# Edge-filtered graph message passing with gated layer normalisation and neighbour means

A Trainium2 kernel in raw Bass, and a series of changes to it. Each change is traced through the code, then its result is given.

The kernel computes edge messages in 196 groups of four 128-edge tiles and scatters them into `s_rows` sorted by `src` block, giving 832 tiles for 49 node blocks. `load_messages` then streams those tiles back through `s_buf` in pieces, GpSimd turns each tile's `src` lane into a one-hot matrix in `hot`, and the tensor engine's `aggregate` multiplies one-hots by messages into four PSUM banks. The scalar engine's `keep` copies five record columns into `rec`, while the vector engine's `take_out` adds each finished bank to the node rows and clears the bank, and the engine then normalises. Gating, a second normalisation and two further edge means follow. It is written in raw form: the order between engines, and nearly all order between dependent instructions of one engine, comes from a semaphore such as `agg_mm`, `hotp_done`, `slot_free`, `summed` or `rec_kept`.

## The inputs

The reference program's inputs, by name, type and shape:

~~~text
x: float32 [6250, 256]
src: int32 [100000]
dst: int32 [100000]
edge_weight: float32 [100000]
L0_gnn_centers: float32 [64]
L0_gnn_widths: float32 [64]
L0_gnn_rbf_w1: float32 [64, 64]
L0_gnn_rbf_b1: float32 [64]
L0_gnn_rbf_w2: float32 [64, 64]
L0_gnn_rbf_b2: float32 [64]
L0_gnn_filt_w1: float32 [64, 256]
L0_gnn_filt_b1: float32 [256]
L0_gnn_filt_w2: float32 [256, 256]
L0_gnn_filt_b2: float32 [256]
L0_gnn_filt_w3: float32 [256, 256]
L0_gnn_filt_b3: float32 [256]
L0_gnn_node_w: float32 [256, 256]
L0_gnn_node_b: float32 [256]
L0_gnn_ln_g: float32 [256]
L0_gnn_ln_b: float32 [256]
L0_gnn_gate_w: float32 [256, 256]
L0_gnn_gate_b: float32 [256]
~~~

## The kernel

This version passes the check below. Parts that the changes do not touch are left out, as marked.

~~~python
import math
from contextlib import ExitStack
import concourse.bass as bass
import concourse.mybir as mybir
P = 128
N = 6250
H = 256
HALF = H // 2
R = 64
NB = -(-N // P)
NP = NB * P
E = 100000
GT = 4
EC = -(-E // (P * 16)) * 16
G0 = EC // GT
TAIL = NB - 1
ST = EC + TAIL
SR = ST + NB
assert ST % 16 == 0 and G0 % 4 == 0
G1 = ST // GT
CT = 16
SC = ST // CT
PT = 8
PC = ST // PT
PAD_NODE = NP - 1
RF = 5
RW = H + RF
DW = HALF + 2
CB = 7
CHUNKS = NB // CB
ACW = HALF + 1
GW = GT * P // 2
NB2 = 2 * NB
CUTOFF = 10.0
EPS_W = 1e-5
EPS_LN = 1e-5
VB = 4
SLOTS = 4
BY_ACT = 0
RSQRT = 0x5F3759DF
ROUND = 1.5 * 2.0 ** 23
def build(nc, x, xT, src, dst, wgt, wrow, cols, rows, ln_gb, w1, w2T, f1, f2, f3, node_w, gate_w, out):
    f32, bf16, i32 = mybir.dt.float32, mybir.dt.bfloat16, mybir.dt.int32
    ALU, ACT, AX = mybir.AluOpType, mybir.ActivationFunctionType, mybir.AxisListType
    y_rows = nc.dram_tensor("y_rows", (NP, H), f32).ap()
    x1_half = nc.dram_tensor("x1_half", (NP, HALF), f32).ap()
    s_rows = nc.dram_tensor("s_rows", (SR * P, RW), f32).ap()
    d_rows = nc.dram_tensor("d_rows", ((SR + ST) * P, DW), f32).ap()
    SPARE = SR * P
    env_row = nc.dram_tensor("env_row", (1, EC * P), f32).ap()
    with ExitStack() as ctx:
        def sb(name, shape, dt=f32):
            return ctx.enter_context(nc.sbuf_tensor(name, shape, dt))
        def sem(name):
            return ctx.enter_context(nc.semaphore(name))
        lane = sb("lane", [P, P])
        ident = sb("ident", [P, P])
        before = sb("before", [P, P])
        ones = sb("ones", [P, P])
        ident_b = sb("ident_b", [P, P], bf16)
        before_b = sb("before_b", [P, P], bf16)
# ... lines 62 to 83 left out
        TROW = (0, 32, 64)
        TB = (7, 4)
        WIDTH = (H, ACW, ACW)
# ... lines 87 to 107 left out
        AW = 28200
        arena = sb("arena", [P, AW])
        at = 0
        def take(*shape, dt=f32, base=None):
            nonlocal at
            n = math.prod(shape)
            w = n if dt is not bf16 else n // 2
            v = arena[:, at:at + w]
            at += w
            assert at <= AW, at
            if dt is not f32:
                v = v.bitcast(dt)
            if len(shape) == 2:
                v = v.rearrange("p (a b) -> p a b", a=shape[0])
            if len(shape) == 3:
                v = v.rearrange("p (a b c) -> p a b c", a=shape[0], b=shape[1])
            return v
        natrec = take(EC, 4)
        blk2 = take(EC, 2)
        gath = [take(GT, H) for _ in range(4)]
        msg = [take(GT, RW) for _ in range(4)]
        de = [take(2, GW) for _ in range(4)]
        sq = take(GW)
        th = [take(GW) for _ in range(2)]
        up1 = take(GW)
        rcp = take(GW)
        rbf = [take(GW) for _ in range(2)]
        s1 = [take(GW) for _ in range(2)]
        s2 = take(2, GT * P)
        s3 = take(2, GT * P)
        hot_r = [take(GT, NB2, dt=bf16) for _ in range(2)]
        prod = take(GT, NB2)
        wt = take(EC)
        key = [take(EC).bitcast(i32) for _ in range(2)]
        at = 0
        s_buf = [take(PT, RW) for _ in range(4)]
        hot = [take(GT, P) for _ in range(4)]
        apart = [take(GT, P) for _ in range(2)]
        node_at = at
        resid = take(NB * H)
        h_c = [resid[:, c * CB * H:(c + 1) * CB * H] for c in range(CHUNKS)]
        at = 0
        tr_c, gate_c = [take(CB * H) for _ in range(2)], [take(CB * H) for _ in range(2)]
        assert at <= node_at
        at = node_at + NB * H
        spare_at, unused = take(ST), take(ST)
        at = 0
        acc = [take(NB * ACW) for _ in range(2)]
        d_buf = [take(CT, DW) for _ in range(2)]
        drow = [take(GT, DW) for _ in range(4)]
        hot_b = [take(GT, P, dt=bf16) for _ in range(2)]
# ... lines 159 to 168 left out
        def early(n):
            nonlocal at2
            at2 += n
            assert at2 <= NB * H
            return agg[:, at2 - n:at2]
        xt_c = [early(CB * H).rearrange("p (k n) -> p k n", k=2) for _ in range(2)]
        y_c = [early(CB * H).rearrange("p (j n) -> p j n", j=CB) for _ in range(2)]
        wr, ea, eb = early(EC), early(EC), early(EC)
        tile_no = early(ST)
        reached = early(ST)[0:NB, :].bitcast(bf16).rearrange("p (f t) -> p f t", f=2)
        rec_flat = rec[:, :, :].rearrange("p a b -> p (a b)")
# ... lines 180 to 191 left out
        hot_a, hot_c = take(EC // 16, 8, 16, dt=bf16), take(8, EC, dt=bf16)
        assert at <= EC * 6 + 4 * GT * H + 4 * GT * RW + 4 * 2 * GW + 9 * GW + 4 * GT * P
        ps = ctx.enter_context(nc.psum_tensor("ps", [P, 8, 512], f32))
        row_in, edges_in, first_in, rows_in, weights_in = (
# ... lines 196 to 206 left out
        tiles_set, starts_mm, reached_set, table_mm, table_set = (
            sem("tiles_set"), sem("starts_mm"), sem("reached_set"), sem("table_mm"), sem("table_set"))
        y_mm, y_evac = sem("y_mm"), sem("y_evac")
        xt_in = [sem(f"xt_in{b}") for b in range(2)]
        y_out = [sem(f"y_out{b}") for b in range(2)]
        bases_set = sem("bases_set")
        hot_done, rank_mm, prod_done, rank_done = sem("hot_done"), sem("rank_mm"), sem("prod_done"), sem("rank_done")
        de_in = [sem(f"de_in{b}") for b in range(4)]
        squared, tanh_done, rbf_done, rbf_chain = sem("squared"), sem("tanh_done"), sem("rbf_done"), sem("rbf_chain")
        l1_mm, l23_mm, l4_mm, l5_mm = sem("l1_mm"), sem("l23_mm"), sem("l4_mm"), sem("l5_mm")
        s1_done, s2_done, s3_done = sem("s1_done"), sem("s2_done"), sem("s3_done")
        idx_staged, rec_staged = sem("idx_staged"), sem("rec_staged")
        gathered = [sem(f"gathered{b}") for b in range(4)]
        msg_done, opened, biased = sem("msg_done"), sem("opened"), sem("biased")
        scattered = [sem(f"scattered{b}") for b in range(4)]
        s_in = [sem(f"s_in{b}") for b in range(4)]
        rec_kept = sem("rec_kept")
        banks_open = sem("banks_open")
        apart_set, hots_done, hotp_done, agg_mm = sem("apart_set"), sem("hots_done"), sem("hotp_done"), sem("agg_mm")
        summed, slot_free = sem("summed"), sem("slot_free")
        x1_set, x1_out = sem("x1_set"), sem("x1_out")
        x_in = sem("x_in")
        nv = sem("nv")
        normed = sem("normed")
        tr_mm, tr_evac, gate_mm, gate_evac = (
            sem("tr_mm"), sem("tr_evac"), sem("gate_mm"), sem("gate_evac"))
        hotb_done, turned_mm, hott_done, spread_mm, scaled_b = (
            sem("hotb_done"), sem("turned_mm"), sem("hott_done"), sem("spread_mm"), sem("scaled_b"))
        spares = sem("spares")
        drow_set, staged_b = sem("drow_set"), sem("staged_b")
        scattered_d = [sem(f"scattered_d{b}") for b in range(4)]
# ... lines 238 to 251 left out
        xT_v = xT.rearrange("(k p) (c n) -> c p k n", p=P, c=CHUNKS)
        s_v = s_rows.rearrange("(t p) f -> p t f", p=P)
        d_v = d_rows.rearrange("(t p) f -> p t f", p=P)
        def hold(eng, s, value):
            eng.wait_ge(s, value)
            eng.sem_inc(carrier)
        def fixed(g):
            return isinstance(g, int)
        def loop(eng, body, n, turns, head, tail):
            for g in range(head):
                body(g, g // turns, g % turns)
            with eng.Fori(head // turns, (n - tail) // turns) as i:
                for b in range(turns):
                    body(turns * i + b, i, b)
            for g in range(n - tail, n):
                body(g, g // turns, g % turns)
        def by_block(t):
            return t.rearrange("p (j n) -> p j n", j=CB)
        def slot_uses(n, b):
            return (n + 1 - b) // 2
        def ahead(g, k):
            return not fixed(g) or g + k < G0
        def places_of(engine, row, g, width):
            return nc.values_load_multi_w_load_instructions(
                table[TROW[row]:TROW[row] + 1, bass.ds(g * GT, GT)], [engine],
                min_val=0, max_val=(NB - 1) * width,
                skip_runtime_bounds_check_because="a count of at most NB block starts, less one, and the "
                                                  "first block starts at tile 0")[1]
        n_weights = 12
        @block.sync
        def _(sp):
# ... lines 283 to 299 left out
            def y_step(c):
                sp.wait_ge(y_evac, 4 * c + 4)
                sp.dma_start(y_v[c], y_c[c % 2]).then_inc(y_out[c % 2], 16)
                if c + 2 < CHUNKS:
                    sp.dma_start(xt_c[c % 2], xT_v[c + 2]).then_inc(xt_in[c % 2], 16)
# ... lines 305 to 308 left out
            def fill_numbers(f, lo, n, most):
                return nc.values_load_multi_w_load_instructions(
                    fill[0:1, f, bass.ds(lo, n)], [mybir.EngineType.SP], min_val=0, max_val=most,
                    skip_runtime_bounds_check_because="the tiles of all blocks together are at most ST")[1]
            def blank_ends(lo, hi):
                for j in range(lo, hi, GT):
                    for r in fill_numbers(0, j, min(GT, hi - j), ST - 1):
                        sp.dma_start(s_v[:, bass.ds(r, 1), :], tpl_s[:, None, :]).then_inc(fill_out, 16)
            def blank_rest(i):
                r = fill_numbers(1, i, 1, ST - 1)[0]
                sp.dma_start(d_v[:, bass.ds(r, 1), :], tpl_d[:, None, :]).then_inc(tail_out, 16)
                for f, v, tpl in ((0, s_v, tpl_s), (1, d_v, tpl_d)):
                    r = fill_numbers(f, NB, 1, ST)[0]
                    sp.dma_start(v[:, bass.ds(r + i, 1), :], tpl[:, None, :]).then_inc(tail_out, 16)
            def load_de(g, q, b):
                if not (fixed(g) and g < 4):
                    sp.wait_ge(rbf_done, g - 3)
                for f, row in ((0, wrow), (1, env_row)):
                    for h in range(2):
                        sp.dma_start(de[b][h * R:(h + 1) * R, f, :],
                                     row[0:1, bass.ds(g * (GT * P) + h * GW, GW)].to_broadcast([R, GW])
                                     ).then_inc(de_in[b], 16)
            y_step(2)
# ... lines 332 to 345 left out
            for g in range(4, 8):
                load_de(g, 1, g % 4)
            for b in range(2):
                sp.wait_ge(y_out[b], 16 * slot_uses(CHUNKS, b))
            sp.wait_ge(table_mm, 2)
            sp.dma_start(agg_n[:, 0:2, :], x_n[:, 0:2, :]).then_inc(x_in, 16)
            with sp.Fori(2, G0 // 4) as i:
                for b in range(4):
                    load_de(4 * i + b, i, b)
                blank_rest(i)
                sp.dma_start(agg_n[:, bass.ds(i, 1), :], x_n[:, bass.ds(i, 1), :]).then_inc(x_in, 16)
            for b in range(4):
                sp.wait_ge(scattered[b], 16 * GT * (G0 // 4))
            sp.wait_ge(tail_out, 16 * 3 * NB)
            def load_messages(c, q, b):
                if not (fixed(c) and c < 4):
                    hold(sp, agg_mm, PT * c - 3 * PT + 1)
                    sp.wait_ge(rec_kept, c - 3)
                sp.dma_start(s_buf[b], s_v[:, bass.ds(c * PT, PT), :]).then_inc(s_in[b], 16)
            def x1_store(c):
                sp.wait_ge(x1_set, c + 1)
                sp.dma_start(x1_v[c], by_block(agg[:, c * CB * H:(c + 1) * CB * H])[:, :, 0:HALF]).then_inc(x1_out, 16)
            loop(sp, load_messages, PC, 4, 4, 0)
            for c in range(CHUNKS):
                x1_store(c)
            for b in range(4):
                sp.wait_ge(scattered_d[b], 16 * GT * (G1 // 4))
            def load_back(c, q, b):
                if not (fixed(c) and c < 2):
                    sp.wait_ge(aggd_mm, 8 * c - 8)
                sp.dma_start(d_buf[b], d_v[:, bass.ds(c * CT, CT), :]).then_inc(d_in[b], 16)
            loop(sp, load_back, SC, 2, 2, 0)
            with sp.Fori(0, CHUNKS) as c:
                sp.wait_ge(last_vector, c + 1)
                sp.wait_ge(last_scalar, c + 1)
                sp.dma_start(out_v[c], agg[:, bass.ds(c * (CB * H), CB * H)].rearrange("p (j n) -> p j n", j=CB)
                             ).then_inc(out_done, 16)
            sp.wait_ge(out_done, 16 * CHUNKS)
        @block.gpsimd
        def _(pool):
            G = nc.gpsimd
            G.iota(lane[:, :], [[1, P]], base=0, channel_multiplier=0,
                   allow_small_or_imprecise_dtypes=True).then_inc(consts, 1)
            G.iota(tile_no, [[1, ST]], base=0, channel_multiplier=0,
                   allow_small_or_imprecise_dtypes=True).then_inc(consts, 1)
            G.memset(ones[:, :], 1.0).then_inc(consts, 1)
            G.memset(ones3[:, :], 1.0).then_inc(consts, 1)
            pool.wait_ge(consts, 4)
            G.affine_select(out=before[:, :], in_=ones[:, :], compare_op=ALU.is_gt, fill=0.0,
                            base=0, pattern=[[1, P]], channel_multiplier=-1).then_inc(consts, 1)
            G.affine_select(out=ident[:, :], in_=ones[:, :], compare_op=ALU.is_equal, fill=0.0,
                            base=0, pattern=[[1, P]], channel_multiplier=-1).then_inc(consts, 1)
            G.iota(mask_i[:, :], [[1, 16]], base=P, channel_multiplier=-1,
                   allow_small_or_imprecise_dtypes=True).then_inc(consts, 1)
            G.affine_select(out=per_b[:, :], in_=ones[:, 0:8], compare_op=ALU.is_ge, fill=0.0,
                            base=0, pattern=[[-16, 8]], channel_multiplier=1).then_inc(consts, 1)
            pool.wait_ge(consts, 8)
# ... lines 403 to 411 left out
            def gather(g, q, b):
                hold(pool, idx_staged, g + 1)
                if not (fixed(g) and g < 4):
                    hold(pool, msg_done, 2 * g - 6)
                for t in range(GT):
                    pool.indirect_dma_start(
                        gath[b][:, t, :], None, y_rows,
                        bass.IndirectOffsetOnAxis(ap=idx[b][:, t:t + 1], axis=0)).then_inc(gathered[b], 16)
            def scatter(g, q, b):
                hold(pool, msg_done, 2 * g + 2)
                hold(pool, rec_staged, 3 * g + 3)
                for t in range(GT):
                    pool.indirect_dma_start(
                        s_rows, bass.IndirectOffsetOnAxis(ap=adr[b][:, t:t + 1], axis=0),
                        msg[b][:, t, :], None).then_inc(scattered[b], 16)
            for g in range(4):
                gather(g, 0, g)
            pool.wait_ge(fill_out, 16 * NB)
            def exchange(g, q, b):
                if ahead(g, 4):
                    scatter(g, q, b)
                    gather(g + 4, q + 1, b)
                else:
                    scatter(g, q, b)
            loop(pool, exchange, G0, 4, 4, 4)
            for b in range(4):
                pool.wait_ge(scattered[b], 16 * GT * (G0 // 4))
            G.iota(spare_at, [[P, ST]], base=0, channel_multiplier=0,
                   allow_small_or_imprecise_dtypes=True).then_inc(spares, 1)
            def one_hot(g, q, b):
                c2, j = b // 2, b % 2
                if j == 0:
                    hold(pool, s_in[c2], 16 * q + 16)
                if not (fixed(g) and g < 4):
                    hold(pool, agg_mm, GT * g - 3 * GT + 1)
                for t in range(BY_ACT, GT):
                    last = G.tensor_scalar(hot[b % 4][:, t, :], lane[:, :], s_buf[c2][:, j * GT + t, H:H + 1],
                                           None, ALU.is_equal)
                last.then_inc(hotp_done, 1)
            loop(pool, one_hot, G1, 8, 8, 0)
            def scatter_back(g, q, b):
                hold(pool, scaled_b, g + 1)
                hold(pool, staged_b, 2 * g + 2)
                for t in range(GT):
                    pool.indirect_dma_start(
                        d_rows, bass.IndirectOffsetOnAxis(ap=adr[b][:, t:t + 1], axis=0),
                        drow[b][:, t, :], None).then_inc(scattered_d[b], 16)
            loop(pool, scatter_back, G1, 4, 4, 0)
            pool.wait_ge(x1_out, 16 * CHUNKS)
            def gather2(g, q, b):
                hold(pool, idx2_staged, g + 1)
                if not (fixed(g) and g < 4):
                    hold(pool, scaled_f, g - 3)
                for t in range(GT):
                    pool.indirect_dma_start(
                        gath2[b][:, t, :], None, x1_half,
                        bass.IndirectOffsetOnAxis(ap=idx[b][:, t:t + 1], axis=0)).then_inc(gathered2[b], 16)
            loop(pool, gather2, G1, 4, 4, 0)
        @block.scalar
        def _(act):
            A = nc.scalar.activation
            act.wait_ge(envelope, 1)
            A(eb, ea, ACT.Sin).then_inc(envelope, 1)
            def y_evacuate(c, b):
                if c >= 2:
                    act.wait_ge(y_out[b], 16 * (c // 2))
                for j in range(4):
                    w = 2 if j < 3 else 1
                    act.wait_ge(y_mm, 4 * c + j + 1)
                    A(y_c[b][:, 2 * j:2 * j + w, :].rearrange("p a b -> p (a b)"),
                      ps[:, j, 0:w * H], ACT.Copy).then_inc(y_evac, 1)
            for c in range(CHUNKS):
                y_evacuate(c, c % 2)
            def radial(g, q, b):
                act.wait_ge(de_in[b], 64 * q + 64)
                if not (fixed(g) and g == 0):
                    act.wait_ge(tanh_done, g)
                A(sq, de[b][:, 0, :], ACT.Square, bias=negc[:, 0:1]).then_inc(squared, 1)
                act.wait_ge(squared, g + 1)
                A(th[b % 2], sq, ACT.Tanh, scale=zscale[:, 0:1]).then_inc(tanh_done, 1)
            def silu1(g, b):
                act.wait_ge(l1_mm, g + 1)
                A(s1[b % 2], ps[:, 0, 0:GW], ACT.Silu, bias=col[:, 2:3]).then_inc(s1_done, 1)
            def silu2(g):
                act.wait_ge(l23_mm, g + 1)
                for m in range(2):
                    A(s2[:, m, :].rearrange("p (h e) -> p h e", h=2),
                      ps[:, 1:3, m * GW:(m + 1) * GW], ACT.Silu, bias=b23[:, m:m + 1]).then_inc(s2_done, 1)
            def silu3(g):
                for m in range(2):
                    act.wait_ge(l4_mm, 2 * g + m + 1)
                    A(s3[:, m, :], ps[:, 3 + m, :], ACT.Silu, bias=col[:, 5 + m:6 + m]).then_inc(s3_done, 1)
            def stage_idx(g, q, b):
                if not (fixed(g) and g < 4):
                    hold(act, gathered[b], 16 * GT * q)
                A(idx[b][:, :], natrec[:, bass.ds(g * GT, GT), 1], ACT.Copy).then_inc(idx_staged, 1)
            def stage_rec(g, q, b):
                if not (fixed(g) and g < 4):
                    hold(act, scattered[b], 16 * GT * q)
                A(msg[b][:, :, H:H + 4], natrec[:, bass.ds(g * GT, GT), :], ACT.Copy).then_inc(rec_staged, 1)
                act.wait_ge(rank_done, g + 1)
                A(msg[b][:, :, H + 4], rank8[b % 2][:, :, 1], ACT.Copy).then_inc(rec_staged, 1)
                A(adr[b][:, :], rank8[b % 2][:, :, 0], ACT.Copy).then_inc(rec_staged, 1)
            def bias_in(g):
                for h in range(2):
                    if fixed(g) and g == 0:
                        act.wait_ge(opened, 1)
                    else:
                        act.wait_ge(msg_done, 2 * g + h - 1)
                    A(ps[:, 5 + h, :], b3[:, :, :].rearrange("p a b -> p (a b)"), ACT.Copy).then_inc(biased, 1)
            def act_group(g, q, b):
                silu2(g)
# ... lines 524 to 528 left out
                    stage_rec(g + 1, q + (b + 1) // 4, (b + 1) % 4)
                    silu1(g + 1, (b + 1) % 4)
                bias_in(g)
                silu3(g)
            act.wait_ge(weights_in, 16 * n_weights)
            act.wait_ge(params_set, 2)
            act.wait_ge(hist_mm, 2)
            act.wait_ge(kept, 4)
            for g in range(4):
                stage_idx(g, 0, g)
            radial(0, 0, 0)
            radial(1, 0, 1)
            stage_rec(0, 0, 0)
            silu1(0, 0)
            loop(act, act_group, G0, 4, 4, 4)
            def keep(c, q, b):
                act.wait_ge(s_in[b], 16 * q + 16)
                A(rec[:, bass.ds(c * PT, PT), :], s_buf[b][:, :, H:H + RF], ACT.Copy).then_inc(rec_kept, 1)
            loop(act, keep, PC, 4, 4, 0)
            act.wait_ge(rec_kept, PC)
            def transposes_out(c):
                if c >= 2:
                    act.wait_ge(gate_mm, 4 * c - 4)
                for j in range(4):
                    w = 4 * P if j < 3 else 2 * P
                    act.wait_ge(tr_mm, 4 * c + j + 1)
                    A(tr_c[c % 2][:, j * 4 * P:j * 4 * P + w], ps[:, j, 0:w], ACT.Copy).then_inc(tr_evac, 1)
            def gates_out(c):
                if c >= 2:
                    act.wait_ge(x1_set, c - 1)
                for j in range(4):
                    w = 2 * H if j < 3 else H
                    act.wait_ge(gate_mm, 4 * c + j + 1)
                    A(gate_c[c % 2][:, j * 2 * H:j * 2 * H + w], ps[:, 4 + j, 0:w], ACT.Tanh,
                      scale=0.5).then_inc(gate_evac, 1)
            act.wait_ge(agg_mm, ST + 1)
            transposes_out(0)
            for c in range(CHUNKS):
# ... lines 567 to 569 left out
            def turned_out(g, b):
                act.wait_ge(turned_mm, g + 1)
                if not (fixed(g) and g < 2):
                    act.wait_ge(spread_mm, g - 1)
                A(hot_t[b % 2], ps[:, b % 2, 0:GT * P // 2].bitcast(bf16), ACT.Copy).then_inc(hott_done, 1)
            def stage_back(g, q, b):
                if not (fixed(g) and g < 4):
                    hold(act, scattered_d[b], 16 * GT * q)
                A(drow[b][:, :, ACW], rec[:, bass.ds(g * GT, GT), 3], ACT.Copy).then_inc(staged_b, 1)
                A(adr[b][:, :], rec[:, bass.ds(g * GT, GT), 4], ACT.Copy).then_inc(staged_b, 1)
            def act_back(g, q, b):
                turned_out(g, b)
                stage_back(g, q, b)
# ... lines 583 to 585 left out
            def stage_idx2(g, q, b):
                if not (fixed(g) and g < 4):
                    hold(act, gathered2[b], 16 * GT * q)
                A(idx[b][:, :], rec[:, bass.ds(g * GT, GT), 1], ACT.Copy).then_inc(idx2_staged, 1)
            def scale_f(g, q, b):
                act.wait_ge(gathered2[b], 16 * GT * q + 16 * GT)
                if not (fixed(g) and g < 2):
                    act.wait_ge(aggf_mm, 2 * g - 2)
                for t in range(GT):
                    last = A(msg2[b % 2][:, t, 0:HALF], gath2[b][:, t, :], ACT.Copy,
                             scale=rec[:, bass.ds(g * GT + t, 1), 2])
                last.then_inc(scaled_f, 1)
            def act_forth(g, q, b):
                if not fixed(g) or g + 3 < G1:
                    stage_idx2(g + 3, q + (b + 3) // 4, (b + 3) % 4)
                scale_f(g, q, b)
# ... lines 602 to 614 left out
        def _(pe):
            mm = nc.tensor.matmul
            def fused():
                pe.wait_ge(weights_in, 16 * n_weights)
                mm(ps[:, 4, 0:H], w2t[:, :], f1s[:, :], start=True, stop=True)
                for m in range(2):
                    last = mm(ps[:, 5, m:m + 1], f1s[:, m * P:(m + 1) * P], col[0:R, 7:8], start=True, stop=True)
                last.then_inc(fused_mm, 1)
# ... lines 623 to 637 left out
            def histogram(f):
                pe.wait_ge(digits_set, f + 1)
                for i in range(EC // 16):
                    last = mm(ps[:, 6, f * P:(f + 1) * P], hot_a[:, i, :, :].rearrange("p a t -> p (a t)"),
                              hot_c[:, :, 16 * i:16 * i + 16], start=(i == 0), stop=(i == EC // 16 - 1))
                last.then_inc(hist_mm, 1)
            def totals(f):
                pe.wait_ge(spread_set, f + 1)
                s = spread[:, :, :].rearrange("p a b -> p (a b)")
                mm(ps[:, TB[f], 0:64], ones[:, :], s, start=True, stop=True)
                mm(ps[0:64, TB[f], 130:131], s, ones[:, 0:1], start=True, stop=True).then_inc(totals_mm, 1)
            def starts_of(f):
                pe.wait_ge(tiles_set, f + 1)
                mm(ps[0:NB, TB[f], 134:135], before[0:NB, 0:NB], ntc[:, f:f + 1], start=True, stop=True
                   ).then_inc(starts_mm, 1)
            def tables(f):
                pe.wait_ge(reached_set, f + 1)
                for k in range(2):
                    last = mm(ps[:, 5 + k, 0:ST // 2], ones_b[0:NB, :],
                              reached[:, f, k * (ST // 2):(k + 1) * (ST // 2)], start=True, stop=True)
                last.then_inc(table_mm, 1)
                if f == 0:
                    pe.wait_ge(table_set, 1)
# ... lines 661 to 677 left out
            def rank_step(g, b, h):
# ... lines 679 to 689 left out
                mm(ps[:, 7, NB2:2 * NB2], ones_b[:, :], cur[:, 2 * h, :],
                   start=False, stop=False, skip_group_check=True).then_inc(rank_mm, 1)
            pe.wait_ge(bases_set, 1)
            mm(ps[:, 7, 0:2 * NB2], ident[:, :],
               offs[:, :, :].rearrange("p a b -> p (a b)")[:, None, :].to_broadcast([P, 2, NB2]),
               start=True, stop=False, skip_group_check=True)
            def layer1(g, b):
                pe.wait_ge(rbf_done, g + 1)
                mm(ps[:, 0, 0:GW], w1d[:, :], rbf[b % 2], start=True, stop=True).then_inc(l1_mm, 1)
            def layer23(g, b):
                pe.wait_ge(s1_done, g + 1)
                for m in range(2):
                    for h in range(2):
                        last = mm(ps[:, 1 + h, m * GW:(m + 1) * GW],
                                  w23[h * R:(h + 1) * R, m * P:(m + 1) * P],
                                  s1[b % 2][h * R:(h + 1) * R, :], start=True, stop=True)
                last.then_inc(l23_mm, 1)
            def layer4(g):
                pe.wait_ge(s2_done, 2 * g + 2)
                for m in range(2):
                    for k in range(2):
                        last = mm(ps[:, 3 + m, :], f2s[:, k, m * P:(m + 1) * P], s2[:, k, :],
                                  start=(k == 0), stop=(k == 1))
                    last.then_inc(l4_mm, 1)
# ... lines 714 to 736 left out
            for h in range(2):
                last = mm(ps[:, 5 + h, :], ident[:, :], f2s[:, :, :].rearrange("p a b -> p (a b)"),
                          start=True, stop=False, skip_group_check=True)
            last.then_inc(opened, 1)
            layer1(0, 0)
            for g in range(2):
                for h in range(2):
                    rank_step(g, g, h)
            loop(pe, pe_group, G0, 4, 4, 4)
            layer5(G0 - 1)
            pe.wait_ge(msg_done, 2 * G0)
            pe.wait_ge(prod_done, 2 * G0)
            for k in range(SLOTS):
                last = mm(ps[:, 4 + k, 0:H], ident[:, :], f2s[:, 0, :], start=True, stop=False, skip_group_check=True)
            last.then_inc(banks_open, 1)
            slots = ps[:, 4:4 + SLOTS, :].rearrange("p a b -> p (a b)")
            def aggregate(g, q, b):
                at = nc.values_load_multi_w_load_instructions(
                    slot_of[0:1, bass.ds(g * GT, GT)], [mybir.EngineType.PE], min_val=0, max_val=(SLOTS - 1) * 512,
                    skip_runtime_bounds_check_because="a number's last two bits, times 512")[1]
                block_no = pe.value_load(slot_of[32:33, bass.ds(g * GT + GT - 1, 1)], min_val=1, max_val=NB)
                pe.wait_ge(slot_free, block_no)
                pe.wait_ge(hotp_done, g + 1)
                for t in range(GT):
                    mm(slots[:, bass.ds(at[t], H)], hot[b % 4][:, t, :],
                       s_buf[b // 2][:, (b % 2) * GT + t, 0:H], start=False, stop=False,
                       skip_group_check=True).then_inc(agg_mm, 1)
            pe.sem_inc(agg_mm)
            loop(pe, aggregate, G1, 8, 8, 0)
            def turn_node(c):
                pe.wait_ge(normed, c + 1)
                for j in range(2 * CB):
                    if j % 4 == 0 and c:
                        pe.wait_ge(tr_evac, 4 * c + j // 4 - 3)
                    last = nc.tensor.transpose(ps[:, j // 4, (j % 4) * P:(j % 4 + 1) * P],
                                               h_c[c][:, j * P:(j + 1) * P], ident[:, :])
                    if j % 4 == 3 or j == 2 * CB - 1:
                        last.then_inc(tr_mm, 1)
            def gate_node(c):
                for j in range(CB):
                    if j % 2 == 0:
# ... lines 778 to 781 left out
                    for k in range(2):
                        mm(o, tr_c[c % 2][:, (2 * j + k) * P:(2 * j + k + 1) * P], gws[:, k, :],
                           start=(k == 0), stop=False)
                    last = mm(o, ones3[:, :], bias3[:, 2, :], start=False, stop=True)
                    if j % 2 or j == CB - 1:
                        last.then_inc(gate_mm, 1)
# ... lines 788 to 810 left out
            def pe_back(g, q, b):
                if not fixed(g) or g + 1 < G1:
                    turn(g + 1, b + 1)
                spread_rows(g, b)
# ... lines 815 to 817 left out
            loop(pe, pe_back, G1, 4, 4, 4)
            pe.wait_ge(scaled_b, G1)
            def sum_rows(g, q, b):
                pe.wait_ge(hotd_done, g + 1)
# ... lines 822 to 839 left out
        def _(dve):
            V = nc.vector
            def stepper(s, start=0):
                n = [0]
                def step(ins):
                    n[0] += 1
                    ins.then_inc(s, 1)
                    dve.wait_ge(s, start + n[0])
# ... lines 848 to 914 left out
            def lanes(f):
                step(V.tensor_scalar(dig_i, key[f], P - 1, None, ALU.bitwise_and))
                V.tensor_copy(natrec[:, :, 3 * f], dig_i).then_inc(kept, 1)
# ... lines 918 to 940 left out
            def tiles_of(f):
                step(V.tensor_scalar(ntc_i[:, :], ps[0:NB, TB[f], 130:131], 1.0, float(P - 1), ALU.max, ALU.add))
                step(V.tensor_scalar(ntc_i[:, :], ntc_i[:, :], 7, None, ALU.logical_shift_right))
                V.tensor_copy(ntc[:, f:f + 1], ntc_i[:, :]).then_inc(tiles_set, 1)
            def reach(f):
                dve.wait_ge(starts_mm, f + 1)
                step(V.tensor_copy(startc[:, f:f + 1], ps[0:NB, TB[f], 134:135]))
                V.tensor_scalar(reached[:, f, :], tile_no[0:NB, :], startc[:, f:f + 1], None,
                                ALU.is_ge).then_inc(reached_set, 1)
# ... lines 950 to 974 left out
            def product(g, b, h):
                dve.wait_ge(rank_mm, 2 * g + h + 1)
                if h == 0 and not (fixed(g) and g == 0):
                    dve.wait_ge(rank_done, g)
                V.tensor_tensor(prod[:, 2 * h:2 * h + 2, :], hot_r[b % 2][:, 2 * h:2 * h + 2, :],
                                ps[:, 7, 0:2 * NB2].rearrange("p (t n) -> p t n", t=2), ALU.mult).then_inc(prod_done, 1)
            def ranked(g, b):
                dve.wait_ge(prod_done, 2 * g + 2)
                if not (fixed(g) and g < 2):
                    dve.wait_ge(rec_staged, 3 * g - 3)
                V.tensor_reduce(rank8[b % 2][:, :, :].rearrange("p t f -> p (t f)"),
                                prod.rearrange("p t (f n) -> p (t f) n", f=2), AX.X, ALU.add).then_inc(rank_done, 1)
# ... lines 987 to 1037 left out
            for g in range(2):
# ... lines 1039 to 1042 left out
                if g == 0:
                    radial_basis(1, 1)
            loop(dve, dve_group, G0, 4, 4, 4)
            for b in range(2):
                dve.wait_ge(y_out[b], 16 * slot_uses(CHUNKS, b))
# ... lines 1048 to 1051 left out
            def inverse_root(of):
                step(V.tensor_scalar(var_eps[:, :], of[:, :, 1], EPS_LN, None, ALU.add))
                step(V.tensor_scalar(halved[:, :], var_eps[:, :].bitcast(i32), 1, None, ALU.logical_shift_right))
                step(V.tensor_scalar(rstd[:, :].bitcast(i32), halved[:, :], -1.0, float(RSQRT), ALU.mult, ALU.add))
                for _ in range(3):
                    step(V.tensor_tensor(newton[:, :], rstd[:, :], rstd[:, :], ALU.mult))
                    step(V.scalar_tensor_tensor(newton[:, :], newton[:, :], -0.5, var_eps[:, :], ALU.mult, ALU.mult))
                    step(V.scalar_tensor_tensor(rstd[:, :], newton[:, :], 1.5, rstd[:, :], ALU.add, ALU.mult))
            def normalise(to, src):
                for j in range(CB):
                    last = V.tensor_scalar(by_block(to)[:, j, :], by_block(src)[:, j, :], mv[:, j, 0:1],
                                           rstd[:, j:j + 1], ALU.subtract, ALU.mult)
                return last
            dve.wait_ge(x_in, 16 * (NB - 1))
            dve.wait_ge(banks_open, 1)
            for k in range(SLOTS):
                V.memset(ps[:, 4 + k, 0:H], 0.0).then_inc(slot_free, 1)
            def take_out(n):
                last_tile = dve.value_load(ends[0:1, n:n + 1], min_val=1, max_val=ST + 1)
                dve.wait_ge(agg_mm, last_tile)
                bank = ps[:, 4 + n % SLOTS, 0:H]
                V.tensor_tensor(resid[:, n * H:(n + 1) * H], agg[:, n * H:(n + 1) * H], bank, ALU.add).then_inc(summed, 1)
                dve.wait_ge(summed, n + 1)
                V.memset(bank, 0.0).then_inc(slot_free, 1)
            for c in range(CHUNKS):
                for j in range(CB):
                    n = c * CB + j
                    take_out(n)
                    last = V.bn_stats(stats[:, j, :], resid[:, n * H:(n + 1) * H])
                step(last)
                for j in range(CB):
                    last = V.bn_aggr(mv[:, j, :], stats[:, j, :])
                step(last)
                inverse_root(mv)
                step(normalise(h_c[c], h_c[c]))
                hb = by_block(h_c[c])
                step(V.tensor_tensor(hb, hb, gb[:, 0:1, :].to_broadcast([P, CB, H]), ALU.mult))
                V.tensor_tensor(hb, hb, gb[:, 1:2, :].to_broadcast([P, CB, H]), ALU.add).then_inc(normed, 1)
            for c in range(CHUNKS):
                dve.wait_ge(normed, c + 1)
                dve.wait_ge(gate_evac, 4 * c + 4)
                gate = gate_c[c % 2]
                rows_of = agg[:, c * CB * H:(c + 1) * CB * H]
                step(V.scalar_tensor_tensor(gate, gate, 1.0, h_c[c], ALU.add, ALU.mult))
                step(V.scalar_tensor_tensor(gate, gate, 0.5, rows_of, ALU.mult, ALU.add))
                for j in range(CB):
                    last = V.bn_stats(stats[:, j, :], by_block(gate)[:, j, :])
                step(last)
                for j in range(CB):
                    last = V.bn_aggr(mv[:, j, :], stats[:, j, :])
                step(last)
                inverse_root(mv)
                normalise(rows_of, gate).then_inc(x1_set, 1)
            dve.wait_ge(x1_set, CHUNKS)
            dve.wait_ge(rec_kept, PC)
            for k in range(4):
                V.memset(drow[k][:, :, HALF:ACW], 1.0)
            for k in range(2):
                last = V.memset(msg2[k][:, :, HALF:ACW], 1.0)
            last.then_inc(drow_set, 1)
            dve.wait_ge(drow_set, 1)
            def one_hot_of(to, column, g, s):
                V.tensor_tensor(to, lane[:, None, :].to_broadcast([P, GT, P]),
                                column.to_broadcast([P, GT, P]), ALU.is_equal).then_inc(s, 1)
            def hot_back(g, b):
                if not (fixed(g) and g < 2):
                    dve.wait_ge(turned_mm, g - 1)
                one_hot_of(hot_b[b % 2], rec[:, bass.ds(g * GT, GT), 0:1], g, hotb_done)
            def scale_back(g, q, b):
                if not (fixed(g) and g < 4):
                    dve.wait_ge(scattered_d[b], 16 * GT * q)
                dve.wait_ge(spread_mm, g + 1)
                V.tensor_tensor(drow[b][:, :, 0:HALF], rec[:, bass.ds(g * GT, GT), 2:3].to_broadcast([P, GT, HALF]),
                                ps[:, 2 + b % 2, :].rearrange("p (t n) -> p t n", t=GT), ALU.mult).then_inc(scaled_b, 1)
            def dve_back(g, q, b):
                if not fixed(g) or g + 2 < G1:
                    hot_back(g + 2, b)
                scale_back(g, q, b)
                if fixed(g) and g < 2:
                    V.memset(acc[g], 0.0).then_inc(mean_steps, 1)
# ... lines 1132 to 1134 left out
            dve.wait_ge(spares, 1)
            step(V.tensor_scalar(unused, rec[:, :, 3], 0.0, None, ALU.is_lt))
            step(V.tensor_tensor(unused, unused, spare_at, ALU.mult))
            step(V.tensor_tensor(rec[:, :, 4], rec[:, :, 4], unused, ALU.add))
            loop(dve, dve_back, G1, 4, 4, 4)
            dve.wait_ge(mean_steps, 2)
            def hots(g, q, b):
# ... lines 1142 to 1160 left out
            def dve_both(g, q, b):
                hots(g, q, b)
                if not (fixed(g) and g == 0):
                    sums(1, g - 1, (b + 7) % 8)
                    sums(0, g - 1, (b + 7) % 8)
            loop(dve, dve_both, G1, 8, 8, 0)
            sums(1, G1 - 1, 7)
            sums(0, G1 - 1, 7)
            dve.wait_ge(addedf, GT * G1)
            dve.wait_ge(addedd, GT * G1)
            step = stepper(mean_steps, 2)
            for k in range(2):
# ... lines 1173 to 1199 left out
def kernel(x, src, dst, edge_weight, L0_gnn_centers, L0_gnn_widths, L0_gnn_rbf_w1, L0_gnn_rbf_b1,
# ... lines 1201 to 1206 left out
    def arr(a):
        return np.ascontiguousarray(np.asarray(a))
    def edges(a, pad):
        a = np.asarray(a)
        return np.concatenate([a, np.full(P * EC - E, pad, a.dtype)])
    xp = np.concatenate([np.asarray(x), np.zeros((NP - N, H), np.float32)])
    twice = lambda a: np.tile(np.asarray(a), 2)
# ... lines 1214 to 1216 left out
    rows = np.tile(np.concatenate([np.asarray(a) for a in (L0_gnn_filt_b3, L0_gnn_node_b, L0_gnn_gate_b)]), (3, 1))
    arrays = {
# ... lines 1219 to 1222 left out
        "w1": arr(L0_gnn_rbf_w1), "w2T": arr(np.tile(np.asarray(L0_gnn_rbf_w2).T, (1, 2))),
# ... lines 1224 to 1227 left out
    args = [nc.dram_tensor(k, a.shape, mybir.dt.from_np(a.dtype), kind="ExternalInput").ap()
            for k, a in arrays.items()]
    out = nc.dram_tensor("out", (NP, H), mybir.dt.float32, kind="ExternalOutput").ap()
# ... lines 1231 to 1234 left out
~~~

## The check

Each version is built for the chip and then run in the instruction-level simulator with its race detector on. The run must end, and the outputs must be finite and agree with the reference within bounds. A version can fail by a data race (a PSUM bank conflict among them), a semaphore race, a deadlock, NaN or inf, wrong values, a read of memory that it has not written, or a refusal by the build. The simulator fills memory that was never written with NaN and refuses most reads of bytes that still belong to an earlier tile.

## Change 1, to the kernel above

~~~diff
--- before.py
+++ after.py
@@ -1077,6 +1077,7 @@
                 for j in range(CB):
                     n = c * CB + j
                     take_out(n)
+                    dve.wait_ge(summed, n + 1)
                     last = V.bn_stats(stats[:, j, :], resid[:, n * H:(n + 1) * H])
                 step(last)
                 for j in range(CB):
@@ -1103,7 +1104,7 @@
                 inverse_root(mv)
                 normalise(rows_of, gate).then_inc(x1_set, 1)
             dve.wait_ge(x1_set, CHUNKS)
-            dve.wait_ge(rec_kept, PC)
+            dve.wait_ge(rec_kept, SC)
             for k in range(4):
                 V.memset(drow[k][:, :, HALF:ACW], 1.0)
             for k in range(2):
~~~

The change adds a second wait on `summed` before each `bn_stats` over `resid`, and lowers the vector engine's `rec_kept` wait before the `drow` and `msg2` memsets from `PC` to `SC`. Two things are to be checked: whether every `keep` copy into `rec` is ordered before the vector engine's later uses of `rec`, and whether `summed` reaches `n + 1` at each added wait.

`keep` adds one to `rec_kept` per copy, and `loop(act, keep, PC, 4, 4, 0)` makes 104 calls. `SC` is 52, so the lowered wait by itself covers half of the copies. On the scalar engine the loop is followed by `act.wait_ge(rec_kept, PC)`, and `gates_out`, which increments `gate_evac`, is defined below that line. Every `gate_evac` increment therefore comes from an instruction issued after all 104 copies have completed.

The vector engine passes `dve.wait_ge(gate_evac, 4 * c + 4)` for c = 0 to 6, the last asking for 28, before it reaches the `rec_kept` line. All of `rec` is thus written before the memsets and before the later reads in `unused`, `hot_back` and `scale_back`.

`summed` rises by one with each `tensor_tensor` of `take_out`, called for n = 0 to 48 in order. `take_out(n)` already holds the engine at `dve.wait_ge(summed, n + 1)` before its memset. The added line asks for the same n + 1, so it is met on arrival, up to 49 of 49.

Verdict: it passes the check.

Result: the version passed the check.

## Change 2, on top of change 1

~~~diff
--- before.py
+++ after.py
@@ -20,8 +20,6 @@
 G1 = ST // GT
 CT = 16
 SC = ST // CT
-PT = 8
-PC = ST // PT
 PAD_NODE = NP - 1
 RF = 5
 RW = H + RF
@@ -36,7 +34,7 @@
 EPS_LN = 1e-5
 VB = 4
 SLOTS = 4
-BY_ACT = 0
+BY_ACT = 2
 RSQRT = 0x5F3759DF
 ROUND = 1.5 * 2.0 ** 23
 def build(nc, x, xT, src, dst, wgt, wrow, cols, rows, ln_gb, w1, w2T, f1, f2, f3, node_w, gate_w, out):
@@ -140,7 +138,7 @@
         wt = take(EC)
         key = [take(EC).bitcast(i32) for _ in range(2)]
         at = 0
-        s_buf = [take(PT, RW) for _ in range(4)]
+        s_buf = [take(CT, RW) for _ in range(2)]
         hot = [take(GT, P) for _ in range(4)]
         apart = [take(GT, P) for _ in range(2)]
         node_at = at
@@ -219,7 +217,7 @@
         gathered = [sem(f"gathered{b}") for b in range(4)]
         msg_done, opened, biased = sem("msg_done"), sem("opened"), sem("biased")
         scattered = [sem(f"scattered{b}") for b in range(4)]
-        s_in = [sem(f"s_in{b}") for b in range(4)]
+        s_in = [sem(f"s_in{b}") for b in range(2)]
         rec_kept = sem("rec_kept")
         banks_open = sem("banks_open")
         apart_set, hots_done, hotp_done, agg_mm = sem("apart_set"), sem("hots_done"), sem("hotp_done"), sem("agg_mm")
@@ -358,14 +356,18 @@
                 sp.wait_ge(scattered[b], 16 * GT * (G0 // 4))
             sp.wait_ge(tail_out, 16 * 3 * NB)
             def load_messages(c, q, b):
-                if not (fixed(c) and c < 4):
-                    hold(sp, agg_mm, PT * c - 3 * PT + 1)
-                    sp.wait_ge(rec_kept, c - 3)
-                sp.dma_start(s_buf[b], s_v[:, bass.ds(c * PT, PT), :]).then_inc(s_in[b], 16)
+                if not (fixed(c) and c < 2):
+                    hold(sp, agg_mm, CT * c - CT + 1)
+                    sp.wait_ge(rec_kept, c - 1)
+                sp.dma_start(s_buf[b], s_v[:, bass.ds(c * CT, CT), :]).then_inc(s_in[b], 16)
             def x1_store(c):
                 sp.wait_ge(x1_set, c + 1)
                 sp.dma_start(x1_v[c], by_block(agg[:, c * CB * H:(c + 1) * CB * H])[:, :, 0:HALF]).then_inc(x1_out, 16)
-            loop(sp, load_messages, PC, 4, 4, 0)
+            load_messages(0, 0, 0)
+            load_messages(1, 0, 1)
+            with sp.Fori(1, SC // 2) as i:
+                for b in range(2):
+                    load_messages(2 * i + b, i, b)
             for c in range(CHUNKS):
                 x1_store(c)
             for b in range(4):
@@ -439,7 +441,7 @@
             G.iota(spare_at, [[P, ST]], base=0, channel_multiplier=0,
                    allow_small_or_imprecise_dtypes=True).then_inc(spares, 1)
             def one_hot(g, q, b):
-                c2, j = b // 2, b % 2
+                c2, j = b // 4, b % 4
                 if j == 0:
                     hold(pool, s_in[c2], 16 * q + 16)
                 if not (fixed(g) and g < 4):
@@ -541,11 +543,23 @@
             stage_rec(0, 0, 0)
             silu1(0, 0)
             loop(act, act_group, G0, 4, 4, 4)
-            def keep(c, q, b):
-                act.wait_ge(s_in[b], 16 * q + 16)
-                A(rec[:, bass.ds(c * PT, PT), :], s_buf[b][:, :, H:H + RF], ACT.Copy).then_inc(rec_kept, 1)
-            loop(act, keep, PC, 4, 4, 0)
-            act.wait_ge(rec_kept, PC)
+            def one_hot(g, q, b):
+                c2, j = b // 4, b % 4
+                if j == 0:
+                    act.wait_ge(s_in[c2], 16 * q + 16)
+                    A(rec[:, bass.ds(g * GT, CT), :], s_buf[c2][:, :, H:H + RF], ACT.Copy).then_inc(rec_kept, 1)
+                if not (fixed(g) and g < 2):
+                    act.wait_ge(hots_done, g - 1)
+                for t in range(BY_ACT):
+                    last = A(apart[b % 2][:, t, :], lane[:, :], ACT.Square, scale=-1.0,
+                             bias=s_buf[c2][:, j * GT + t, H:H + 1])
+                last.then_inc(apart_set, 1)
+                act.wait_ge(apart_set, g + 1)
+                if not (fixed(g) and g < 4):
+                    act.wait_ge(agg_mm, GT * g - 3 * GT + 1)
+                A(hot[b % 4][:, 0:BY_ACT, :], apart[b % 2][:, 0:BY_ACT, :], ACT.Relu, scale=-1.0,
+                  bias=ones[:, 0:1]).then_inc(hots_done, 1)
+            loop(act, one_hot, G1, 8, 8, 0)
             def transposes_out(c):
                 if c >= 2:
                     act.wait_ge(gate_mm, 4 * c - 4)
@@ -756,10 +770,11 @@
                     skip_runtime_bounds_check_because="a number's last two bits, times 512")[1]
                 block_no = pe.value_load(slot_of[32:33, bass.ds(g * GT + GT - 1, 1)], min_val=1, max_val=NB)
                 pe.wait_ge(slot_free, block_no)
+                pe.wait_ge(hots_done, g + 1)
                 pe.wait_ge(hotp_done, g + 1)
                 for t in range(GT):
                     mm(slots[:, bass.ds(at[t], H)], hot[b % 4][:, t, :],
-                       s_buf[b // 2][:, (b % 2) * GT + t, 0:H], start=False, stop=False,
+                       s_buf[b // 4][:, (b % 4) * GT + t, 0:H], start=False, stop=False,
                        skip_group_check=True).then_inc(agg_mm, 1)
             pe.sem_inc(agg_mm)
             loop(pe, aggregate, G1, 8, 8, 0)
@@ -1071,7 +1086,6 @@
                 dve.wait_ge(agg_mm, last_tile)
                 bank = ps[:, 4 + n % SLOTS, 0:H]
                 V.tensor_tensor(resid[:, n * H:(n + 1) * H], agg[:, n * H:(n + 1) * H], bank, ALU.add).then_inc(summed, 1)
-                dve.wait_ge(summed, n + 1)
                 V.memset(bank, 0.0).then_inc(slot_free, 1)
             for c in range(CHUNKS):
                 for j in range(CB):
~~~

The change regroups `s_buf` into two `CT`-tile buffers, has the scalar engine build two of each group's four one-hots behind `hots_done`, and drops the `summed` wait inside `take_out`. Two things are to be checked: whether the memset of `bank` stays ordered after the `tensor_tensor` that reads it, and whether `load_messages` refills an `s_buf` only after all its readers finish.

In `take_out` the `tensor_tensor` reads `bank`, which is `ps[:, 4 + n % SLOTS, 0:H]`, and the next vector instruction is `V.memset(bank, 0.0)` over the same words. The last wait before the pair is `dve.wait_ge(agg_mm, last_tile)`, which stands ahead of the `tensor_tensor` and so cannot report its end. The `summed` wait in the caller comes only after `take_out` returns, behind the memset. It orders `bn_stats` after the write of `resid`, but nothing orders the clearing write after the read of the bank. The Trainium skill's page "VectorE: DVE Perf Modes" calls the DRAIN between two ops a start-to-start gap and not a data-visibility fence, so queue order does not replace the wait. The first call, n = 0 on PSUM bank 4, already breaks.

The refill is sound. Piece c waits for 16(c − 1) + 1 on `agg_mm`, all matmuls through piece c − 2 plus the initial one, and for c − 1 on `rec_kept`. Both one-hot builders precede those matmuls through `hots_done` and `hotp_done`. The unordered write to `ps` is a data race.

Verdict: it fails with a data race.

Result: the version failed with a data race.

~~~text
RaceCondition: Single-core race (core 0)
WRITE(ps) without proper synchronization with prior op READ(ps) which is DVE instruction #3274, but this WRITE is only synchronized with DVE instructions through #3271.
Prior Instruction I-6808 : DVE TensorTensor wait:S[agg_mm]>=R[DVE_tmp_load_ends_6798] out=[dt.float32@arena_set+11424:[[28200, 128], [1, 256]]] in=[dt.float32@agg_set:[[12544, 128], [1, 256]], dt.float32@ps_set+2048:[[4096, 128], [1, 256]]] op=AluOpType.add  update:S[summed]++1
Current Instruction I-6809 : DVE Memset out=[dt.float32@ps_set+2048:[[4096, 128], [1, 256]]] mode=Const constant=0  update:S[slot_free]++1
~~~

## Change 3, to the kernel above

~~~diff
--- before.py
+++ after.py
@@ -1071,7 +1071,6 @@
                 dve.wait_ge(agg_mm, last_tile)
                 bank = ps[:, 4 + n % SLOTS, 0:H]
                 V.tensor_tensor(resid[:, n * H:(n + 1) * H], agg[:, n * H:(n + 1) * H], bank, ALU.add).then_inc(summed, 1)
-                dve.wait_ge(summed, n + 1)
                 V.memset(bank, 0.0).then_inc(slot_free, 1)
             for c in range(CHUNKS):
                 for j in range(CB):
~~~

The change removes the wait on `summed` that stood in `take_out` between the `tensor_tensor` writing `resid` and the memset of `bank`. Two things are to be checked: whether the memset clears `bank` only after the `tensor_tensor` has read it, and whether each `bn_stats` reads its slice of `resid` only after the `tensor_tensor` has finished writing it.

`take_out` now issues `V.tensor_tensor(...)`, with `bank` as an input and an increment of `summed`, directly followed by `V.memset(bank, 0.0)`. Both cover the 256 words of `ps[:, 4 + n % SLOTS, 0:H]`. The wait on `agg_mm` ahead of them tells that the tensor engine has finished the block, and it is passed before the `tensor_tensor` begins. No wait on `summed` separates the read from the clearing write. The Trainium skill's page "VectorE: DVE Perf Modes" says that the DRAIN between consecutive ops is a start-to-start gap and no visibility fence, so issue order gives no completed read. For n = 0 the memset writes bank 4 while the read of it is still unordered.

`bn_stats` is a second fault. It reads `resid[:, n * H:(n + 1) * H]` with no wait since the `tensor_tensor` that writes it. The same page reports one intervening Vector op as enough to remove the stale read on a chip, and the memset is one, but the detector asks for a semaphore. The memset is issued before `bn_stats`, so the race on `ps` is met first.

Verdict: it fails with a data race.

Result: the version failed with a data race.

~~~text
RaceCondition: Single-core race (core 0)
WRITE(ps) without proper synchronization with prior op READ(ps) which is DVE instruction #3274, but this WRITE is only synchronized with DVE instructions through #3271.
Prior Instruction I-6761 : DVE TensorTensor wait:S[agg_mm]>=R[DVE_tmp_load_ends_6751] out=[dt.float32@arena_set+11424:[[28200, 128], [1, 256]]] in=[dt.float32@agg_set:[[12544, 128], [1, 256]], dt.float32@ps_set+2048:[[4096, 128], [1, 256]]] op=AluOpType.add  update:S[summed]++1
Current Instruction I-6762 : DVE Memset out=[dt.float32@ps_set+2048:[[4096, 128], [1, 256]]] mode=Const constant=0  update:S[slot_free]++1
~~~

## Change 4, on top of change 1

~~~diff
--- before.py
+++ after.py
@@ -20,8 +20,6 @@
 G1 = ST // GT
 CT = 16
 SC = ST // CT
-PT = 8
-PC = ST // PT
 PAD_NODE = NP - 1
 RF = 5
 RW = H + RF
@@ -36,7 +34,7 @@
 EPS_LN = 1e-5
 VB = 4
 SLOTS = 4
-BY_ACT = 0
+BY_ACT = 2
 RSQRT = 0x5F3759DF
 ROUND = 1.5 * 2.0 ** 23
 def build(nc, x, xT, src, dst, wgt, wrow, cols, rows, ln_gb, w1, w2T, f1, f2, f3, node_w, gate_w, out):
@@ -140,7 +138,7 @@
         wt = take(EC)
         key = [take(EC).bitcast(i32) for _ in range(2)]
         at = 0
-        s_buf = [take(PT, RW) for _ in range(4)]
+        s_buf = [take(CT, RW) for _ in range(2)]
         hot = [take(GT, P) for _ in range(4)]
         apart = [take(GT, P) for _ in range(2)]
         node_at = at
@@ -219,7 +217,7 @@
         gathered = [sem(f"gathered{b}") for b in range(4)]
         msg_done, opened, biased = sem("msg_done"), sem("opened"), sem("biased")
         scattered = [sem(f"scattered{b}") for b in range(4)]
-        s_in = [sem(f"s_in{b}") for b in range(4)]
+        s_in = [sem(f"s_in{b}") for b in range(2)]
         rec_kept = sem("rec_kept")
         banks_open = sem("banks_open")
         apart_set, hots_done, hotp_done, agg_mm = sem("apart_set"), sem("hots_done"), sem("hotp_done"), sem("agg_mm")
@@ -358,14 +356,18 @@
                 sp.wait_ge(scattered[b], 16 * GT * (G0 // 4))
             sp.wait_ge(tail_out, 16 * 3 * NB)
             def load_messages(c, q, b):
-                if not (fixed(c) and c < 4):
-                    hold(sp, agg_mm, PT * c - 3 * PT + 1)
-                    sp.wait_ge(rec_kept, c - 3)
-                sp.dma_start(s_buf[b], s_v[:, bass.ds(c * PT, PT), :]).then_inc(s_in[b], 16)
+                if not (fixed(c) and c < 2):
+                    hold(sp, agg_mm, CT * c - CT + 1)
+                    sp.wait_ge(rec_kept, c - 1)
+                sp.dma_start(s_buf[b], s_v[:, bass.ds(c * CT, CT), :]).then_inc(s_in[b], 16)
             def x1_store(c):
                 sp.wait_ge(x1_set, c + 1)
                 sp.dma_start(x1_v[c], by_block(agg[:, c * CB * H:(c + 1) * CB * H])[:, :, 0:HALF]).then_inc(x1_out, 16)
-            loop(sp, load_messages, PC, 4, 4, 0)
+            load_messages(0, 0, 0)
+            load_messages(1, 0, 1)
+            with sp.Fori(1, SC // 2) as i:
+                for b in range(2):
+                    load_messages(2 * i + b, i, b)
             for c in range(CHUNKS):
                 x1_store(c)
             for b in range(4):
@@ -439,7 +441,7 @@
             G.iota(spare_at, [[P, ST]], base=0, channel_multiplier=0,
                    allow_small_or_imprecise_dtypes=True).then_inc(spares, 1)
             def one_hot(g, q, b):
-                c2, j = b // 2, b % 2
+                c2, j = b // 4, b % 4
                 if j == 0:
                     hold(pool, s_in[c2], 16 * q + 16)
                 if not (fixed(g) and g < 4):
@@ -541,11 +543,23 @@
             stage_rec(0, 0, 0)
             silu1(0, 0)
             loop(act, act_group, G0, 4, 4, 4)
-            def keep(c, q, b):
-                act.wait_ge(s_in[b], 16 * q + 16)
-                A(rec[:, bass.ds(c * PT, PT), :], s_buf[b][:, :, H:H + RF], ACT.Copy).then_inc(rec_kept, 1)
-            loop(act, keep, PC, 4, 4, 0)
-            act.wait_ge(rec_kept, PC)
+            def one_hot(g, q, b):
+                c2, j = b // 4, b % 4
+                if j == 0:
+                    act.wait_ge(s_in[c2], 16 * q + 16)
+                    A(rec[:, bass.ds(g * GT, CT), :], s_buf[c2][:, :, H:H + RF], ACT.Copy).then_inc(rec_kept, 1)
+                if not (fixed(g) and g < 2):
+                    act.wait_ge(hots_done, g - 1)
+                for t in range(BY_ACT):
+                    last = A(apart[b % 2][:, t, :], lane[:, :], ACT.Square, scale=-1.0,
+                             bias=s_buf[c2][:, j * GT + t, H:H + 1])
+                last.then_inc(apart_set, 1)
+                act.wait_ge(apart_set, g + 1)
+                if not (fixed(g) and g < 4):
+                    act.wait_ge(agg_mm, GT * g - 3 * GT + 1)
+                A(hot[b % 4][:, 0:BY_ACT, :], apart[b % 2][:, 0:BY_ACT, :], ACT.Relu, scale=-1.0,
+                  bias=ones[:, 0:1]).then_inc(hots_done, 1)
+            loop(act, one_hot, G1, 8, 8, 0)
             def transposes_out(c):
                 if c >= 2:
                     act.wait_ge(gate_mm, 4 * c - 4)
@@ -759,7 +773,7 @@
                 pe.wait_ge(hotp_done, g + 1)
                 for t in range(GT):
                     mm(slots[:, bass.ds(at[t], H)], hot[b % 4][:, t, :],
-                       s_buf[b // 2][:, (b % 2) * GT + t, 0:H], start=False, stop=False,
+                       s_buf[b // 4][:, (b % 4) * GT + t, 0:H], start=False, stop=False,
                        skip_group_check=True).then_inc(agg_mm, 1)
             pe.sem_inc(agg_mm)
             loop(pe, aggregate, G1, 8, 8, 0)
@@ -1077,7 +1091,6 @@
                 for j in range(CB):
                     n = c * CB + j
                     take_out(n)
-                    dve.wait_ge(summed, n + 1)
                     last = V.bn_stats(stats[:, j, :], resid[:, n * H:(n + 1) * H])
                 step(last)
                 for j in range(CB):
~~~

The change regroups `s_buf` into two `CT`-tile buffers, gives the scalar engine two of each group's four one-hots, and drops the `summed` wait after `take_out`. Two things are to be checked: whether `aggregate` reads `hot[b % 4][:, 0:BY_ACT, :]` only after the scalar engine's `Relu` has written it, and whether `bn_stats` reads `resid` only after its `tensor_tensor` has finished.

`hot[b % 4]` now has two writers. GpSimd runs `range(BY_ACT, GT)`, tiles 2 and 3, and adds to `hotp_done`. The scalar engine squares into `apart`, waits on `apart_set`, then its `Relu` writes `hot[b % 4][:, 0:BY_ACT, :]`, tiles 0 and 1, and adds to `hots_done`. `aggregate` waits on `slot_free`, which the vector engine raises, and on `hotp_done`; it has no wait on `hots_done`. GpSimd's `one_hot` waits on `s_in` and `agg_mm`, so its count carries nothing about that group's `Relu` either. The first matmul of group 0, t = 0, reads `hot[0][:, 0, :]` unordered against the write of that tile: a data race.

A second fault follows from it. `agg_mm` no longer implies that the scalar engine has read its `bias` column from `s_buf`, and `rec_kept` counts only the copy at j = 0, so a refill can overtake the later `Square` reads. The first refill, c = 2, needs `agg_mm` at 17, after group 0's matmuls, so the matmul is met first.

For `bn_stats`, `take_out` keeps `dve.wait_ge(summed, n + 1)` after its `tensor_tensor`; that place holds.

Verdict: it fails with a data race.

Result: the version failed with a data race.

~~~text
RaceCondition: Single-core race (core 0)
READ(arena) without proper synchronization with prior op WRITE(arena) which is Activation instruction #2581, but this READ is only synchronized with Activation instructions through #2577.
Prior Instruction I-2202 : ACT Activation wait:S[apart_set]>=1 out=[dt.float32@arena_set+8352:[[28200, 128], [1, 256]]] in=[dt.float32@arena_set+10400:[[28200, 128], [1, 256]], dt.float32@ones_set:[[128, 128], [1, 1]], -1, 0] func=ActivationFunctionType.Relu  update:S[hots_done]++1
Current Instruction I-3798 :  PE Matmult out=[dt.float32@ps_set:R[PE_tmp_3796][[4096, 128], [1, 256]]] in=[dt.float32@arena_set:[[28200, 128], [1, 256]], dt.float32@arena_set+8352:[[28200, 128], [1, 128]]] start_tensor_calc=False stop_tensor_calc=False tile_size=(128, 128) tile_position=(0, 0)  update:S[agg_mm]++1
~~~

## Change 5, on top of change 1

~~~diff
--- before.py
+++ after.py
@@ -20,8 +20,6 @@
 G1 = ST // GT
 CT = 16
 SC = ST // CT
-PT = 8
-PC = ST // PT
 PAD_NODE = NP - 1
 RF = 5
 RW = H + RF
@@ -36,7 +34,7 @@
 EPS_LN = 1e-5
 VB = 4
 SLOTS = 4
-BY_ACT = 0
+BY_ACT = 2
 RSQRT = 0x5F3759DF
 ROUND = 1.5 * 2.0 ** 23
 def build(nc, x, xT, src, dst, wgt, wrow, cols, rows, ln_gb, w1, w2T, f1, f2, f3, node_w, gate_w, out):
@@ -140,7 +138,7 @@
         wt = take(EC)
         key = [take(EC).bitcast(i32) for _ in range(2)]
         at = 0
-        s_buf = [take(PT, RW) for _ in range(4)]
+        s_buf = [take(CT, RW) for _ in range(2)]
         hot = [take(GT, P) for _ in range(4)]
         apart = [take(GT, P) for _ in range(2)]
         node_at = at
@@ -358,14 +356,18 @@
                 sp.wait_ge(scattered[b], 16 * GT * (G0 // 4))
             sp.wait_ge(tail_out, 16 * 3 * NB)
             def load_messages(c, q, b):
-                if not (fixed(c) and c < 4):
-                    hold(sp, agg_mm, PT * c - 3 * PT + 1)
-                    sp.wait_ge(rec_kept, c - 3)
-                sp.dma_start(s_buf[b], s_v[:, bass.ds(c * PT, PT), :]).then_inc(s_in[b], 16)
+                if not (fixed(c) and c < 2):
+                    hold(sp, agg_mm, CT * c - CT + 1)
+                    sp.wait_ge(rec_kept, c - 1)
+                sp.dma_start(s_buf[b], s_v[:, bass.ds(c * CT, CT), :]).then_inc(s_in[b], 16)
             def x1_store(c):
                 sp.wait_ge(x1_set, c + 1)
                 sp.dma_start(x1_v[c], by_block(agg[:, c * CB * H:(c + 1) * CB * H])[:, :, 0:HALF]).then_inc(x1_out, 16)
-            loop(sp, load_messages, PC, 4, 4, 0)
+            load_messages(0, 0, 0)
+            load_messages(1, 0, 1)
+            with sp.Fori(1, SC // 2) as i:
+                for b in range(2):
+                    load_messages(2 * i + b, i, b)
             for c in range(CHUNKS):
                 x1_store(c)
             for b in range(4):
@@ -439,7 +441,7 @@
             G.iota(spare_at, [[P, ST]], base=0, channel_multiplier=0,
                    allow_small_or_imprecise_dtypes=True).then_inc(spares, 1)
             def one_hot(g, q, b):
-                c2, j = b // 2, b % 2
+                c2, j = b // 4, b % 4
                 if j == 0:
                     hold(pool, s_in[c2], 16 * q + 16)
                 if not (fixed(g) and g < 4):
@@ -541,11 +543,23 @@
             stage_rec(0, 0, 0)
             silu1(0, 0)
             loop(act, act_group, G0, 4, 4, 4)
-            def keep(c, q, b):
-                act.wait_ge(s_in[b], 16 * q + 16)
-                A(rec[:, bass.ds(c * PT, PT), :], s_buf[b][:, :, H:H + RF], ACT.Copy).then_inc(rec_kept, 1)
-            loop(act, keep, PC, 4, 4, 0)
-            act.wait_ge(rec_kept, PC)
+            def one_hot(g, q, b):
+                c2, j = b // 4, b % 4
+                if j == 0:
+                    act.wait_ge(s_in[c2], 16 * q + 16)
+                    A(rec[:, bass.ds(g * GT, CT), :], s_buf[c2][:, :, H:H + RF], ACT.Copy).then_inc(rec_kept, 1)
+                if not (fixed(g) and g < 2):
+                    act.wait_ge(hots_done, g - 1)
+                for t in range(BY_ACT):
+                    last = A(apart[b % 2][:, t, :], lane[:, :], ACT.Square, scale=-1.0,
+                             bias=s_buf[c2][:, j * GT + t, H:H + 1])
+                last.then_inc(apart_set, 1)
+                act.wait_ge(apart_set, g + 1)
+                if not (fixed(g) and g < 4):
+                    act.wait_ge(agg_mm, GT * g - 3 * GT + 1)
+                A(hot[b % 4][:, 0:BY_ACT, :], apart[b % 2][:, 0:BY_ACT, :], ACT.Relu, scale=-1.0,
+                  bias=ones[:, 0:1]).then_inc(hots_done, 1)
+            loop(act, one_hot, G1, 8, 8, 0)
             def transposes_out(c):
                 if c >= 2:
                     act.wait_ge(gate_mm, 4 * c - 4)
@@ -756,10 +770,11 @@
                     skip_runtime_bounds_check_because="a number's last two bits, times 512")[1]
                 block_no = pe.value_load(slot_of[32:33, bass.ds(g * GT + GT - 1, 1)], min_val=1, max_val=NB)
                 pe.wait_ge(slot_free, block_no)
+                pe.wait_ge(hots_done, g + 1)
                 pe.wait_ge(hotp_done, g + 1)
                 for t in range(GT):
                     mm(slots[:, bass.ds(at[t], H)], hot[b % 4][:, t, :],
-                       s_buf[b // 2][:, (b % 2) * GT + t, 0:H], start=False, stop=False,
+                       s_buf[b // 4][:, (b % 4) * GT + t, 0:H], start=False, stop=False,
                        skip_group_check=True).then_inc(agg_mm, 1)
             pe.sem_inc(agg_mm)
             loop(pe, aggregate, G1, 8, 8, 0)
@@ -1077,7 +1092,6 @@
                 for j in range(CB):
                     n = c * CB + j
                     take_out(n)
-                    dve.wait_ge(summed, n + 1)
                     last = V.bn_stats(stats[:, j, :], resid[:, n * H:(n + 1) * H])
                 step(last)
                 for j in range(CB):
~~~

The change regroups `s_buf` into two `CT`-tile buffers, gives the scalar engine two of each group's four one-hots with a `hots_done` wait in `aggregate`, and drops the `summed` wait after `take_out`. Two things are to be checked: whether the `agg_mm` and `rec_kept` thresholds in `load_messages` cover every reader of the refilled `s_buf`, and whether `bn_stats` reads `resid` only once written.

Piece c refills the buffer that held piece c − 2, tiles up to 16(c − 1) − 1. The hold asks `agg_mm` for 16c − 15, which is those 16(c − 1) matmuls plus the one from `pe.sem_inc(agg_mm)`. `rec_kept` at c − 1 counts the copies of pieces 0 to c − 2, one per 16 tiles at j == 0. The remaining readers are GpSimd's `tensor_scalar` and the scalar engine's `Square`. GpSimd's are counted by `hotp_done`; each `Square` precedes its `Relu` through `apart_set`, and the `Relu` adds to `hots_done`. `aggregate` waits for both at g + 1 before its matmuls, so `agg_mm` covers these readers too.

The counts agree: two loads ahead and `Fori(1, SC // 2)` with two turns make 52 pieces, `s_in[c2]` reaches 16q + 16 for piece 2q + c2, and the vector engine's `rec_kept` wait of `SC` equals all 52 copies.

`take_out(n)` issues the `tensor_tensor` into `resid`, then `dve.wait_ge(summed, n + 1)`, then the memset. Only after it returns is `bn_stats` issued, so the slice is complete, and the removed second wait asked for the same n + 1.

Verdict: it passes the check.

Result: the version passed the check.

## Change 6, to the kernel above

~~~diff
--- before.py
+++ after.py
@@ -36,7 +36,7 @@
 EPS_LN = 1e-5
 VB = 4
 SLOTS = 4
-BY_ACT = 0
+BY_ACT = 2
 RSQRT = 0x5F3759DF
 ROUND = 1.5 * 2.0 ** 23
 def build(nc, x, xT, src, dst, wgt, wrow, cols, rows, ln_gb, w1, w2T, f1, f2, f3, node_w, gate_w, out):
~~~

The change sets `BY_ACT` to 2, so the GpSimd `one_hot` loop runs over tiles 2 and 3 of each group instead of all four. Two things are to be checked: whether every tile of `hot[b % 4]` that `aggregate` multiplies has been written for that group, and whether `hotp_done` reaching `g + 1` covers all the writes to `hot` that those matmuls read.

`one_hot` on GpSimd runs `for t in range(BY_ACT, GT)`, now t = 2 and 3. On the scalar engine this stage is `keep`, which writes `rec` and nothing in `hot`. `aggregate` still runs `for t in range(GT)` and multiplies `hot[b % 4][:, t, :]` for all four tiles. Tiles 0 and 1 of each of the four `hot` buffers are therefore never built: 416 of the 832 tiles use whatever the arena holds. `hot` starts at word 4·8·261 = 8352. In the message stage the words of those tiles belonged to `gath[3]` (7776 to 8800), `msg[0]` (to 9844) and `msg[1]` (to 10888). They hold finite node rows and messages, so the products are not NaN.

`hotp_done` still rises once per group, on the write of tile 3, so `aggregate` and all counts on `agg_mm` proceed. Each Q7 core takes its instructions in strict FIFO order, so that count also covers tile 2. It says nothing about tiles 0 and 1, which have no writer. The messages of half of the tiles are spread over the nodes by old data instead of by their lane, and the output is wrong.

Verdict: it gives wrong values.

Result: the version gave wrong values.

~~~text
output 0 (6250, 256): relative error 2.868e-01 (under 2e-2 is asked for); farthest at (4688, 23): 5.576066493988037 for 0.14335937798023224
~~~
